# A change to a kernel

A Trainium2 kernel in raw Bass. Each change is traced through the code before it is run; then its result is given, and at the end why.

## The inputs

The reference program's inputs, by name, type and shape:

~~~text
L0_attn_x: float32 [4, 1024, 128]
L0_attn_time_decay: float32 [1, 1, 128]
L0_attn_time_first: float32 [1, 1, 128]
L0_attn_time_mix_k: float32 [1, 1, 128]
L0_attn_time_mix_v: float32 [1, 1, 128]
L0_attn_time_mix_r: float32 [1, 1, 128]
L0_attn_Wk: float32 [128, 128]
L0_attn_Wv: float32 [128, 128]
L0_attn_Wr: float32 [128, 128]
L0_attn_Wo: float32 [128, 128]
L0_ffn_w_gate: int32 [384, 128]
L0_ffn_w_up: int32 [384, 128]
L0_ffn_w_down: int32 [128, 384]
L1_attn_Wq: float32 [128, 128]
L1_attn_bq: float32 [128]
L1_attn_Wk: float32 [128, 128]
L1_attn_bk: float32 [128]
L1_attn_Wv: float32 [128, 128]
L1_attn_bv: float32 [128]
L1_attn_Wo: float32 [128, 128]
L1_attn_bo: float32 [128]
L1_ffn_ln_gamma: float32 [128]
L1_ffn_ln_beta: float32 [128]
L1_ffn_abel_w: float32 [128, 128]
L1_ffn_abel_b: float32 [128]
L1_ffn_moe_gate_w: float32 [128, 8]
L1_ffn_moe_gate_b: float32 [8]
L1_ffn_ew1: float32 [8, 128, 256]
L1_ffn_eb1: float32 [8, 256]
L1_ffn_ew2: float32 [8, 256, 128]
L1_ffn_eb2: float32 [8, 128]
L1_ffn_gens: float32 [3, 128, 128]
L1_ffn_gc_w: float32 [256, 1]
L1_ffn_gc_b: float32 [1]
~~~

## The kernel

This version passes the check below. Parts that the changes do not touch are left out, as marked.

~~~python
from contextlib import ExitStack
import concourse.bass as bass
from concourse import mybir
ALU = mybir.AluOpType
ACT = mybir.ActivationFunctionType
F32 = mybir.dt.float32
F16 = mybir.dt.float16
BF16 = mybir.dt.bfloat16
I32 = mybir.dt.int32
U32 = mybir.dt.uint32
AX = mybir.AxisListType
RMAX = bass.bass_isa.ReduceOp.max
# ... lines 13 to 27 left out
    before = [v for v in range(u) if MM1_BANK[v] == MM1_BANK[u]]
# ... lines 29 to 31 left out
def after(eng, sem, count):
    if isinstance(count, int) and count <= 0:
        return
    eng.wait_ge(sem, count)
# ... lines 36 to 45 left out
    def link(self, instruction, wait=None):
# ... lines 47 to 102 left out
def macaron_kernel(nc, ins, out):
# ... lines 104 to 108 left out
    E, _, EH = ins["L1_ffn_ew1"].shape
# ... lines 110 to 114 left out
    with ctx:
# ... lines 116 to 120 left out
        psum = ctx.enter_context(nc.psum_tensor("bank", [P, 8 * CH], F32))
        bank = [psum[:, i * CH:(i + 1) * CH] for i in range(8)]
# ... lines 123 to 183 left out
        arena = sb("arena", [P, 34600])
# ... lines 185 to 194 left out
        tm = Buffers()
        tm.XN = a.take([1 + 2 * CH])
        tm.PM = a.take([1 + 2 * CH])
        tm.SA = a.take([1 + 2 * CH])
        tm.SB = a.take([1 + 2 * CH])
        tm.d = a.take([2, CH])
        tm.rl = a.take([4, CH])
        tm.ex = a.take([8, CH])
        tm.f2v = a.take([CH])
        tm.e2v = a.take([CH])
        tm.n1 = a.take([CH])
        tm.n2 = a.take([CH])
        tm.num = a.take([CH])
        tm.ns = a.take([CH])
        tm.den = a.take([CH])
        tm.lnd = a.take([CH])
        tm.r0 = a.take([CH])
        tm.t = a.take([CH])
        tm.y0 = a.take([CH])
        tm.sr = a.take([2, CH])
        tm.y = a.take([2, CH])
# ... lines 216 to 237 left out
        mo = Buffers()
        mo.xn = a.take([CH])
        mo.xhi = a.take([2, CH], F16)
        mo.xlo = a.take([2, CH], F16)
        mo.wB = a.take([2, E, CH])
        mo.hw = a.take([4, CH])
        mo.hhi = a.take([8, CH], F16)
        mo.hlo = a.take([8, CH], F16)
        mo.ab = a.take([2, CH])
        mo.dm = a.take([CH])
        mo.r = a.take([CH])
        mo.lgs = a.take([TILES, E])
        mo.top = a.take([TILES, E])
        mo.topi = a.take([TILES, E], U32)
        mo.topf = a.take([TILES, E])
        mo.dtop = a.take([TILES])
        mo.th = a.take([TILES])
        mo.eq = a.take([2, TILES, E])
        mo.sum = a.take([TILES, E])
        mo.diff = a.take([TILES, E])
        mo.wd = a.take([TILES, E])
# ... lines 259 to 286 left out
        mo.wT = a.take([2, CH])
# ... lines 288 to 359 left out
        TM.ex = sem("mix_ex")
# ... lines 361 to 368 left out
        TM.e2v = sem("mix_e2v")
        TM.num = sem("mix_num")
# ... lines 371 to 383 left out
        MO.wpT = sem("moe_wpT")
        MO.wT = sem("moe_wT")
# ... lines 386 to 389 left out
        MO.wd = sem("moe_wd")
# ... lines 391 to 491 left out
        def _(sp):
# ... lines 493 to 531 left out
            def routes(c):
                sp.wait_ge(MO.wT, c + 1)
                for k in range(E // 2):
                    after(sp, MO.wB[k], 16 * c)
                sp.dma_start(wrows[c % 2], mo.wT[0:E, c % 2, :]).then_inc(MO.wd, 16)
                sp.wait_ge(MO.wd, 16 * (c + 1))
# ... lines 538 to 555 left out
        def _(pool):
# ... lines 557 to 592 left out
            def bias_parts():
# ... lines 594 to 598 left out
                for k in range(3):
# ... lines 600 to 602 left out
                    if k < 2:
                        chain.link(pool.tensor_tensor(sm.bias_left[:, k, :], left, sm.bias_part[:, k, :],
                                                      ALU.subtract))
# ... lines 606 to 635 left out
            def low_fold(blocks):
                for g in blocks:
                    pool.wait_ge(S0.fhi, g + 1)
                    pool.tensor_tensor(ew2lo[:, TILES * g:TILES * g + TILES, :].rearrange("p a b -> p (a b)"),
                                       sm.blkT[:, g, :],
                                       ew2hi[:, TILES * g:TILES * g + TILES, :].rearrange("p a b -> p (a b)"),
                                       ALU.subtract).then_inc(S0.flo, 1)
            def ahead(S, first, number):
# ... lines 644 to 648 left out
                if number == 3:
                    pool.wait_ge(S0.small2, 1)
                    pool.memset(mo.wT, 0.0)
            def ffn0(S, first, number):
                def step(i, p, lead, mid, lag):
                    if mid:
                        for j in range(HB if lead else HB - 1):
                            u = HB * p + j
                            pool.wait_ge(S.hhi, HB * i + j + 1)
                            pool.tensor_tensor(f0.hlo[:, u, :], f0.h[:, u % 2, :], f0.hhi[:, u, :],
                                               ALU.subtract).then_inc(S.hlo, 1)
                        if number == 3 and not lag:
# ... lines 661 to 664 left out
            def mixing(S, first, number):
                pool.wait_ge(S.init, 1)
                def step(i, p, far, lead, mid, lag):
                    o = p * CH
                    if mid:
# ... lines 670 to 677 left out
                        pool.tensor_tensor(tm.num, tm.n1, tm.e2v, ALU.add).then_inc(S.num, 1)
                        pool.wait_ge(S.num, 3 * i + 1)
                        pool.wait_ge(S.sr, i + 1)
                        pool.tensor_tensor(tm.ns, tm.num, tm.sr[:, p, :], ALU.mult).then_inc(S.num, 1)
                        pool.wait_ge(S.num, 3 * i + 2)
                        pool.wait_ge(S.dex, 2 * i + 2)
                        pool.tensor_tensor(tm.y0, tm.ns, tm.r0, ALU.mult).then_inc(S.num, 1)
                deep_pipeline(pool, first, NCH, step)
            def experts(S, first, number):
                def step(i, p, lead, mid, lag):
                    def low(u):
                        pool.wait_ge(S.hhi, NU * i + u + 1)
                        pool.tensor_tensor(mo.hlo[:, u % 8, :], mo.hw[:, u % 4, :], mo.hhi[:, u % 8, :],
                                           ALU.subtract).then_inc(S.hlo, 1)
# ... lines 692 to 736 left out
        def _(act):
# ... lines 738 to 773 left out
                        A(sm.R, bank[FOLD.m][:, 0:P], ACT.Copy).then_inc(S0.mt, 1)
            def fold_b():
                for g in range(NU // TILES):
                    act.wait_ge(S0.fm, g + 1)
                    A(ew2hi[:, TILES * g:TILES * g + TILES, :].rearrange("p a b -> p (a b)"),
                      bank[FOLD.out[g % 2]][:, :], ACT.Copy, scale=WS)
                    A(sm.blkT[:, g, :], bank[FOLD.out[g % 2]][:, :], ACT.Copy, scale=WS).then_inc(S0.fhi, 1)
                act.wait_ge(S0.fm, NU // TILES + 1)
                act.wait_ge(S0.consts, N_CONST)
                A(ebw[0:E, :], bank[FOLD.small][0:E, P:2 * P], ACT.Copy, scale=WS).then_inc(S0.fhi, 1)
            def normalise(c, zp, sem, first, number, tiles=range(TILES)):
                scale, bias = (rr, nbias2) if number in (4, 6) else (rstd, nbias)
                if tiles[0] == 0 and isinstance(c, int) and c < first + 3:
                    parts = (3, 4, 4) if number == 5 else (1, 2, 4)
                    act.wait_ge(LN.rstd, 4 * (number - 1) + parts[c - first])
                for t in tiles:
                    tile = tile_of(c - first, t, number)
                    last = A(Z[:, zp, t * P:(t + 1) * P], X[:, bass.ds(tile * P, P)], ACT.Identity,
                             bias=bias[:, bass.ds(tile, 1)], scale=scale[:, bass.ds(tile, 1)])
                if tiles[-1] == TILES - 1:
                    last.then_inc(sem, 1)
            def ahead(S, first, number):
                if number > 1:
                    normalise(first, 0, S.z, first, number)
            def ffn0(S, first, number):
                def step(i, p, lead, mid, lag):
                    def low(j):
                        act.wait_ge(S.h, HB * i + j + 1)
                        A(f0.hhi[:, HB * p + j, :], f0.h[:, (HB * p + j) % 2, :], ACT.Copy).then_inc(S.hhi, 1)
                    for j in range(HB):
                        if lead and mid and j == HB - 1:
                            act.wait_ge(S.tr, i + 2)
                            A(f0.xhi[:, 1 - p, :], bank[0][:, :], ACT.Copy).then_inc(S.xhi, 1)
                        if mid and not lead and j > 1:
                            low(j - 1)
                        if mid:
                            act.wait_ge(S.gu, HB * i + j + 1)
                            A(f0.sg[:, (HB * p + j) % 2, :], bank[1 + (HB * p + j) % 2][:, :], ACT.Silu,
                              scale=QSCALE).then_inc(S.sg, 1)
                        if lead and mid and j == 0:
                            normalise(i + 1, 1 - p, S.z, first, number)
                        if mid and j and (lead or j == 1):
                            low(j - 1)
                        if lag and j == 1:
                            act.wait_ge(S.down_mm, i)
                            A(f0.y, bank[5][:, :], ACT.Copy).then_inc(S.y, 1)
                        if lead and not mid and j == HB - 1:
                            act.wait_ge(S.tr, i + 2)
                            A(f0.xhi[:, 1 - p, :], bank[0][:, :], ACT.Copy).then_inc(S.xhi, 1)
                    if mid:
                        low(HB - 1)
                    if mid and not lag:
                        act.wait_ge(LN.rstd, 4 * number)
                pipeline(act, first, NCH, step, led=number == 1)
            def mixing(S, first, number):
                def step(i, p, far, lead, mid, lag):
                    n = 1 - p
                    def decays(m):
                        act.wait_ge(S.d, 2 * (i + 1) + m + 1)
                        for k, sign in enumerate((-1.0, 1.0) if m == 0 else (1.0, -1.0)):
                            A(tm.rl[:, 2 * m + k, :], tm.d[:, m, :], ACT.Relu, scale=sign).then_inc(S.rl, 1)
                        act.wait_ge(S.rl, 4 * (i + 1) + 2 * m + 2)
                        if m:
                            after(act, S.n12, 2 * i)
                        A(tm.ex[:, 4 * n + 2 * m:4 * n + 2 * m + 2, :], tm.rl[:, 2 * m:2 * m + 2, :], ACT.Exp,
                          scale=-1.0).then_inc(S.ex, 1)
                    if far and lead:
                        normalise(i + 2, p, S.z, first, number)
                    if lead:
                        act.preload_act_table_set("natural_log_exp_and_others")
                        decays(0)
                    if far:
                        act.wait_ge(S.tr, i + 3)
                        after(act, S.kv, 3 * (i + 2))
                        o = 1 + p * CH
                        A(tm.XN[:, o:o + CH], bank[0][:, :], ACT.Copy).then_inc(S.xn, 1)
# ... lines 850 to 855 stand in the diff
                        A(tm.lnd, tm.den, ACT.Ln).then_inc(S.dex, 1)
                        act.wait_ge(S.dex, 2 * i + 1)
                        A(tm.r0, tm.lnd, ACT.Exp, scale=-1.0).then_inc(S.dex, 1)
                    if mid and not lead:
                        fold_b()
                    if lead:
                        if lag:
                            act.wait_ge(S.num, 3 * i - 1)
                        act.wait_ge(S.kv, 3 * (i + 1) + 2)
                        A(tm.sr[:, n, :], bank[3 + 3 * n][:, :], ACT.Sigmoid).then_inc(S.sr, 1)
                deep_pipeline(act, first, NCH, step)
            def experts(S, first, number):
                def step(i, p, lead, mid, lag, onward):
                    def high(c, u):
                        act.wait_ge(S.hw, NU * c + u + 1)
                        after(act, S.mm2, NU * c + u - 7)
                        A(mo.hhi[:, u % 8, :], mo.hw[:, u % 4, :], ACT.Copy).then_inc(S.hhi, 1)
                    def copies(i):
                        act.wait_ge(S.tr, i + 2)
                        A(mo.xn, bank[6][:, :], ACT.Copy).then_inc(S.xn, 1)
                        A(mo.xhi[:, 1 - p, :], bank[6][:, :], ACT.Copy).then_inc(S.xhi, 1)
                    for u in range(NU):
                        if mid:
                            act.wait_ge(S.mm1, NU * i + u + 1)
                            A(bank[MM1_BANK[u]][:, :], bank[MM1_BANK[u]][:, :], ACT.Gelu, scale=1.0 / WS,
                              bias=eb1[:, u:u + 1]).then_inc(S.gelu, 1)
                            if u == 1 and not lag:
                                copies(i)
                            if u:
                                high(i, u - 1)
                        if lead and u == 2 and (lag or not mid):
                            copies(i)
                        if onward and u in (10, 11, 12, 15):
                            normalise(i + 2, p, S.z, first, number, [(10, 11, 12, 15).index(u)])
                        if lag and u == 9:
                            act.wait_ge(S.gate, i)
                            A(bank[6][:, :], bank[6][:, :], ACT.Tanh, scale=0.5, bias=gcbh[:, :]).then_inc(S.tg, 1)
                        if lead and u == 6:
                            act.wait_ge(S.dtop, i + 2)
                            A(mo.th, mo.dtop, ACT.Tanh, scale=0.5).then_inc(S.th, 1)
                        if mid and u == 13:
                            act.wait_ge(S.abel_mm, i + 1)
                            A(mo.ab[:, p, :], bank[7][:, :], ACT.Gelu, scale=1.0 / WS, bias=abel_b[:, :])\
                                .then_inc(S.abel, 1)
                    if mid:
                        high(i, NU - 1)
                    if mid and not lag:
                        act.wait_ge(LN.rstd, 4 * number)
                onward_pipeline(act, first, NCH, step)
            def flow(S, first, number):
                def turned_output(c):
                    act.wait_ge(S.oTp, c + 1)
                    after(act, S.out, c)
                    A(fl.oT, bank[4], ACT.Copy).then_inc(S.oT, 1)
                for i in range(-1, NCH + 1):
                    a, b, c = i + 1, i, i - 1
                    now = 0 <= b < NCH
                    if 1 <= c:
                        turned_output(c - 1)
                    if a < NCH:
                        act.wait_ge(S.tr, a + 1)
                        after(act, S.vp, a)
                        A(fl.xT, bank[1], ACT.Copy).then_inc(S.xT, 1)
                    if now:
                        act.wait_ge(S.pr2, b + 1)
                        A(fl.cum2, psum[:, 3 * CH:5 * CH], ACT.Copy).then_inc(S.snap2, 1)
                        act.preload_act_table_set("natural_log_exp_and_others")
                        act.wait_ge(S.con, b + 1)
                        A(fl.cs, fl.con[:, TILES * HEADS:2 * TILES * HEADS], ACT.Exp, scale=place_inv[:, b:b + 1])\
                            .then_inc(S.cs, 1)
                    if a < NCH:
                        act.wait_ge(S.qkp, a + 1)
                        after(act, S.qq, a - 1)
                        qk = fl.qk[:, a % 2, :].rearrange("p (s b c) -> p b s c", s=2, c=P)
                        for m in range(2):
                            A(qk[:, 2 * m:2 * m + 2, :, :], bank[1 + m].rearrange("p (b s c) -> p b s c", b=2, c=P),
# ... lines 932 to 957 left out
        def _(dve):
            TS, TT, STT = dve.tensor_scalar, dve.tensor_tensor, dve.scalar_tensor_tensor
            flat = "p a b -> p (a b)"
            halves = "p (a b) -> p a b"
            def setup():
# ... lines 963 to 966 left out
                STT(out=sm.rr[:, :, 0:P], in0=sm.G, scalar=1.0 / TAYLOR, in1=sm.ident3, op0=ALU.mult, op1=ALU.add)\
# ... lines 968 to 972 left out
                def low(k):
                    dve.wait_ge(S0.f0hi, k + 1)
                    TT(f0lo[:, k, :], bank[k][:, 0:HB * P], f0hi[:, k, :], ALU.subtract).then_inc(S0.f0lo, 1)
                for n, k in enumerate(range(TAYLOR - 1, 0, -1)):
                    for r in range(NROT):
                        dve.wait_ge(S0.hp, NROT * n + r + 1)
                        if k > 1:
                            STT(out=sm.rr[:, r, 0:P], in0=bank[5 + r][:, 0:P], scalar=1.0 / k,
# ... lines 981 to 993 left out
                for i in range(SQUARINGS):
                    for r in range(NROT):
                        dve.wait_ge(S0.loop_pe, NROT * i + r + 1)
                        STT(out=sm.rr[:, r, :], in0=sm.rr[:, r, :], scalar=2.0, in1=bank[5 + r][:, 0:2 * P],
# ... lines 998 to 1009 left out
                TT(f0.xlo[:, 0, :], bank[0][:, :], f0.xhi[:, 0, :], ALU.subtract).then_inc(FF.xlo, 1)
# ... lines 1011 to 1019 left out
                STT(out=ew1lo[:, :, :], in0=sm.ew1, scalar=gamma_s[:, 0:1], in1=ew1hi[:, :, :], op0=ALU.mult,
                    op1=ALU.subtract)
                STT(out=ablo[:, :], in0=sm.ab, scalar=gamma_s[:, 0:1], in1=abhi[:, :], op0=ALU.mult,
                    op1=ALU.subtract)
# ... lines 1024 to 1037 left out
                    last = dve.bn_stats(stats[:, bass.ds(tile, 1), :], X[:, bass.ds(tile * P, P)])
                last.then_inc(LN.bn, 1)
            norm_chain = Chain(dve, LN.dve)
            def variances(number, last):
                chunks = slice(NCH - 1, NCH) if last else slice(1 if number == 1 else 0, NCH - 1)
                dve.wait_ge(LN.bn, NCH * number - 1 - (not last))
                variance_of(chunks, number if number == 6 else 0, LN.var)
            def variance_of(chunks, number, sem):
                part = lambda whole: chunk_cols(whole, chunks, number)
                col = lambda k: part(stats[:, :, k:k + 1].rearrange("p t o -> p (t o)"))
                nm, m, v = part(nmean[:, :]), part(halfd[:, :]), part(var[:, :])
                link = norm_chain.link
                TT(m, col(1), col(4), ALU.subtract).then_inc(LN.dve, 1)
                TT(v, col(2), col(5), ALU.add).then_inc(LN.dve, 1)
                norm_chain.n += 2
                link(STT(out=nm, in0=col(1), scalar=-1.0, in1=col(4), op0=ALU.mult, op1=ALU.subtract))
                TS(nm, nm, 0.5, None, ALU.mult).then_inc(LN.dve, 1)
                norm_chain.n += 1
                link(STT(out=m, in0=m, scalar=0.25, in1=m, op0=ALU.mult, op1=ALU.mult))
                STT(out=v, in0=v, scalar=1.0 / P, in1=m, op0=ALU.mult, op1=ALU.add).then_inc(sem, 1)
            def ahead(S, first, number):
                if number > 1:
                    variances(number, True)
            def add_to_x(c, first, in0, scalar, sem, number=0):
                xc = X[:, bass.ds((c - first) * CH, CH)]
                if number in STRIDED:
                    xc = X4[:, :, bass.ds(c - first, 1), :]
                    in0 = in0.rearrange("p (b n c) -> p b n c", b=TILES, n=1)
                STT(out=xc, in0=in0, scalar=scalar, in1=xc, op0=ALU.mult, op1=ALU.add).then_inc(sem, 1)
            def finish_x(c, first, in0, scalar, sem, count):
                add_to_x(c, first, in0, scalar, sem)
                wait_apart(dve, sem, count)
                tile_stats(c - first)
            def ffn0(S, first, number):
                if first == 0:
                    dve.memset(spare[:, 1:2], 0.0).then_inc(S.x, CREDIT)
                def step(i, p, lead, mid, lag):
                    if lag and not mid:
                        variances(number + 1, False)
                    if mid:
                        for j in range(HB):
                            if lead and j == HB - 1:
                                dve.wait_ge(S.xhi, i + 2)
                                TT(f0.xlo[:, 1 - p, :], bank[0][:, :], f0.xhi[:, 1 - p, :], ALU.subtract)\
                                    .then_inc(S.xlo, 1)
                            u = (HB * p + j) % 2
                            dve.wait_ge(S.sg, HB * i + j + 1)
                            after(dve, S.hlo, HB * i + j - 1)
                            STT(out=f0.h[:, u, :], in0=bank[3 + u][:, :], scalar=QSCALE, in1=f0.sg[:, u, :],
                                op0=ALU.mult, op1=ALU.mult).then_inc(S.h, 1)
                    if mid and not lag and number == FOLD.stage:
                        fold_a()
                    if lead and not mid:
                        dve.wait_ge(S.xhi, i + 2)
                        TT(f0.xlo[:, 1 - p, :], bank[0][:, :], f0.xhi[:, 1 - p, :], ALU.subtract)\
                            .then_inc(S.xlo, 1)
                    if lag:
                        dve.wait_ge(S.down, i)
                        add_to_x(i - 1, first, bank[7][:, :], 0.5 * QSCALE, S.x)
                        if mid and not lead:
                            u = HB * p + HB - 1
                            dve.wait_ge(S.hhi, HB * i + HB)
                            dve.wait_ge(S.hlo, HB * i + HB - 1)
                            TT(f0.hlo[:, u, :], f0.h[:, u % 2, :], f0.hhi[:, u, :], ALU.subtract).then_inc(S.hlo, 1)
                        wait_apart(dve, S.x, i + CREDIT)
                        tile_stats(i - 1 - first)
                pipeline(dve, first, NCH, step, led=number == 1)
            def mixing(S, first, number):
                w, u = wneg[:, 0:1], tvec[:, 1:2]
                dve.memset(tm.XN[:, 0:1], 0.0)
                dve.memset(tm.PM[:, 0:1], FAR)
                dve.memset(tm.SA[:, 0:1], 0.0)
                dve.memset(tm.SB[:, 0:1], 0.0).then_inc(S.init, 1)
                dve.wait_ge(S.init, 1)
                dve.memset(spare[:, 1:2], 0.0).then_inc(S.x, CREDIT)
                def step(i, p, far, lead, mid, lag):
# ... lines 1114 to 1119 stand in the diff
                        dve.wait_ge(S.kv, 3 * (i + 1) + 1)
                        dve.tensor_tensor_scan(tm.PM[:, now], w.to_broadcast([P, CH]), k,
                                               tm.PM[:, c:c + 1] if n else FAR, ALU.add, ALU.max).then_inc(S.pm, 1)
                        dve.wait_ge(S.pm, i + 2)
                        after(dve, S.rl, 4 * (i + 1))
                        STT(out=tm.d[:, 0, :], in0=tm.PM[:, before], scalar=w, in1=k, op0=ALU.add,
                            op1=ALU.subtract).then_inc(S.d, 1)
                        STT(out=tm.d[:, 1, :], in0=k, scalar=u, in1=tm.PM[:, before], op0=ALU.add,
                            op1=ALU.subtract).then_inc(S.d, 1)
                    if lag:
# ... lines 1130 to 1139 stand in the diff
                        dve.wait_ge(S.kv, 3 * i + 3)
                        dve.wait_ge(S.ex, 2 * i + 1)
                        TT(tm.f2v, f2, v, ALU.mult).then_inc(S.f2v, 1)
                        dve.tensor_tensor_scan(tm.SB[:, now], f1, f2, tm.SB[:, o:o + 1] if p else 0.0,
                                               ALU.mult, ALU.add).then_inc(S.scans, 1)
                        dve.wait_ge(S.ex, 2 * i + 2)
                        TT(tm.e2v, e2, v, ALU.mult).then_inc(S.e2v, 1)
# ... lines 1147 to 1152 stand in the diff
                        dve.wait_ge(S.out, i)
                        finish_x(i - 1, first, bank[7][:, :], -1.0, S.x, i + CREDIT)
                deep_pipeline(dve, first, NCH, step)
            def experts(S, first, number):
                own = Chain(dve, S.own, 9)
                if first == 0:
                    dve.memset(spare[:, 1:2], 0.0).then_inc(S.x, CREDIT)
                ZADD = (8, 11, 12, 14)
                def step(i, p, lead, mid, lag):
                    if lag and not mid and number < 6:
                        variances(number + 1, False)
                    n = 1 - p
                    for u in range(NU):
                        if lag and u == 3:
                            dve.wait_ge(S.mm2, NU * i)
                            dve.wait_ge(S.abel, i)
                            STT(out=mo.dm, in0=bank[5][:, :], scalar=0.5 / WS, in1=mo.ab[:, n, :],
                                op0=ALU.mult, op1=ALU.subtract).then_inc(S.dm, 1)
                        if mid:
                            dve.wait_ge(S.gelu, NU * i + u + 1)
                            if u % (2 * EB) == 0:
                                dve.wait_ge(S.wB[u // (2 * EB)], 16 * i + 16)
                            after(dve, S.hlo, NU * i + u - 3)
                            TT(mo.hw[:, u % 4, :], bank[MM1_BANK[u]][:, :], mo.wB[:, p, u // EB, :], ALU.mult)\
                                .then_inc(S.hw, 1)
                        if lead and u == 3:
                            dve.wait_ge(S.xhi, i + 2)
                            TT(mo.xlo[:, n, :], bank[6][:, :], mo.xhi[:, n, :], ALU.subtract).then_inc(S.xlo, 1)
                        if lead and u in ZADD:
                            if u == ZADD[0]:
                                dve.wait_ge(S.z, i + 2)
                                if isinstance(i, int) and i < first + 1:
                                    dve.wait_ge(LN.rstd, 4 * number - (3 if i + 1 == first else 0))
                            k = tile_of(i + 1 - first, ZADD.index(u), number)
                            tile, c = X[:, bass.ds(k * P, P)], bass.ds(k, 1)
# ... lines 1188 to 1193 stand in the diff
                                op1=ALU.mult).then_inc(S.m, 1)
                            dve.wait_ge(S.m, i)
                            STT(out=mo.r, in0=bank[6][:, :], scalar=0.5, in1=mo.ab[:, n, :], op0=ALU.mult,
                                op1=ALU.add).then_inc(S.r, 1)
                        if lead and u == 4:
                            own.at(i + 1)
                            dve.wait_ge(S.logits, i + 2)
                            own.link(TT(mo.lgs, bank[7][:, 0:TILES * E].rearrange("p (t e) -> p t e", e=E),
                                        gate_b4[:, :, :], ALU.add), wait_apart)
                            for t in range(TILES):
                                last = dve.max(mo.top[:, t, :], mo.lgs[:, t, :])
                            own.link(last)
                            TT(mo.dtop.rearrange("p (t o) -> p t o", o=1), mo.top[:, :, 0:1], mo.top[:, :, 1:2],
                               ALU.subtract).then_inc(S.dtop, 1)
                            for t in range(TILES):
                                last = dve.max_index(mo.topi[:, t, :], mo.top[:, t, :], mo.lgs[:, t, :])
                            own.link(last)
                            own.link(dve.tensor_copy(mo.topf, mo.topi))
                        if lead and u == 6:
                            for m in range(2):
                                own.link(TT(mo.eq[:, m, :, :], iota8[:, :, :],
                                            mo.topf[:, :, m:m + 1].to_broadcast([P, TILES, E]), ALU.is_equal))
                            own.link(TT(mo.sum, mo.eq[:, 0, :, :], mo.eq[:, 1, :, :], ALU.add))
                            own.link(TT(mo.diff, mo.eq[:, 0, :, :], mo.eq[:, 1, :, :], ALU.subtract))
                        if lead and u == 7:
                            dve.wait_ge(S.th, i + 2)
                            share = mo.th.rearrange("p (t o) -> p t o", o=1).to_broadcast([P, TILES, E])
                            own.link(TT(mo.wd, mo.diff, share, ALU.mult))
                            own.close()
                            TT(mo.wd, mo.wd, mo.sum, ALU.add).then_inc(S.wpair, 1)
                        if lag and u == 13:
                            dve.wait_ge(S.rT, i)
                            dve.wait_ge(S.zadd, i)
                            if first == 0:
# ... lines 1228 to 1237 stand in the diff
                def turn(c, b):
                    for h in range(2):
                        n = 2 * (TILES * c + b) + h
                        dve.wait_ge(S.s, n + 1)
                        dve.wait_ge(S.qq, c + 1)
                        query = fl.qq[:, c % 2, b * P + h * P // 2:b * P + (h + 1) * P // 2]
                        query = query.rearrange("p (h o d) -> p h o d", d=HD, o=1)
                        TT(fl.prod[:, b % 2, h * CH:(h + 1) * CH].rearrange("p (h m d) -> p h m d", d=HD, m=HD),
                           bank[5 + h].rearrange("p (h m d) -> p h m d", d=HD, m=HD),
                           query.to_broadcast([P, HEADS // 2, HD, HD]), ALU.mult).then_inc(S.prod, 1)
                    dve.wait_ge(S.prod, 2 * (TILES * c + b) + 2)
                    after(dve, S.oTp, c - 1)
                    dve.tensor_reduce(fl.o1[:, c % 2, b * P:(b + 1) * P],
                                      fl.prod[:, b % 2, :].rearrange("p (x d) -> p x d", d=HD), AX.X, ALU.add)\
                        .then_inc(S.o1, 1)
                def row_dots(count, x, cum, out, sem_pr, sem):
                    STT(out=fl.pr, in0=x, scalar=FLOW_EPS, in1=cum, op0=ALU.add, op1=ALU.mult).then_inc(sem_pr, 1)
                    dve.wait_ge(sem_pr, count)
                    dve.tensor_reduce(out, fl.pr.rearrange("p (g d) -> p g d", d=HD), AX.X, ALU.add)\
                        .then_inc(sem, 1)
                def leave(c):
                    dve.wait_ge(S.out, c + 1)
                    add_to_x(c, first, bank[0], 1.0, S.x, number)
                    wait_apart(dve, S.x, c + 1)
                    tile_stats(c, number)
                dve.wait_ge(S0.place, 1)
                for i in range(-1, NCH + 1):
                    a, b, c = i + 1, i, i - 1
                    now = 0 <= b < NCH
                    if 0 <= c:
                        turn(c, 0)
                        turn(c, 1)
                    if 1 <= c:
                        leave(c - 1)
                    if b == NCH:
                        variances(number + 1, False)
                    if now:
                        dve.wait_ge(S.c2, b + 1)
                        row_dots(b + 1, fl.qk[:, b % 2, :], psum[:, 3 * CH:5 * CH], fl.con, S.pr2, S.con)
                    if 0 <= c:
                        turn(c, 2)
                    if now:
                        dve.wait_ge(S.ccp, b + 1)
                        dve.reciprocal(fl.rc, bank[3][:, 0:G]).then_inc(S.rc, 1)
                        dve.wait_ge(S.rc, b + 1)
                        after(dve, S.kc, b)
                        STT(out=fl.comp, in0=fl.cs, scalar=place[:, b:b + 1], in1=fl.rc, op0=ALU.mult, op1=ALU.mult)\
                            .then_inc(S.comp, 1)
                        dve.wait_ge(S.sa, b + 1)
                        dve.wait_ge(S.r1, b + 1)
                        after(dve, S.qq, b)
                        TT(fl.f, fl.r1[:, 0:G], fl.sa, ALU.mult).then_inc(S.f, 1)
                    if now and b:
                        dve.wait_ge(S.bd, b)
                        after(dve, S.oTp, b - 1)
                        TT(fl.bdm[:, b % 2, :].rearrange("p (b x) -> p b x", b=TILES),
                           bank[7].rearrange("p (b x) -> p b x", b=TILES),
                           blockones[:, :].rearrange("p (o x) -> p o x", o=1).to_broadcast([P, TILES, P]), ALU.mult)\
                            .then_inc(S.bdm, 1)
                    if a < NCH:
                        dve.wait_ge(S.c1, a + 1)
                        row_dots(a + 1, fl.qk[:, a % 2, :], psum[:, CH:3 * CH], fl.den, S.pr, S.den1)
                        dve.wait_ge(S.den1, a + 1)
                        after(dve, S.f, a)
                        dve.reciprocal(fl.r1, fl.den).then_inc(S.r1, 1)
                        dve.wait_ge(S.r1, a + 1)
                        after(dve, S.w2, a)
                        TS(fl.rn, fl.r1, place[:, a:a + 1], None, ALU.mult).then_inc(S.rn, 1)
                    if 0 <= c:
                        turn(c, 3)
                leave(NCH - 1)
            setup()
            stages(dve, ffn0, mixing, experts, flow, ahead)
        @block.tensor
        def _(pe):
# ... lines 1313 to 1393 left out
            def ffn0(S, first, number):
                def step(i, p, lead, mid, lag):
                    for j in range(HB):
# ... lines 1397 to 1406 left out
                        if lag and j == 1:
# ... lines 1408 to 1414 left out
                        if number == FOLD.stage and mid and not lag and j == 1:
# ... lines 1416 to 1418 left out
                    if lag:
# ... lines 1420 to 1425 left out
                pipeline(pe, first, NCH, step, led=number == 1)
            def mixing(S, first, number):
                pe.wait_ge(S.init, 1)
                def step(i, p, far, lead, mid, lag):
                    if mid and not lead:
                        pe.wait_ge(S.xn, NCH)
                        pe.wait_ge(S.d, 2 * NCH)
                        pe.wait_ge(S.sr, NCH)
                        pe.wait_ge(S.e2v, NCH - 1)
                        fold_a()
                    if far:
                        turn_chunk(Z, p, S.z, i + 3, S.tr)
                    if lag:
                        pe.wait_ge(S.y, i)
                        after(pe, S.x, i - 1 + CREDIT)
                        for t in range(TILES):
                            tok = slice(t * P, (t + 1) * P)
                            last = mm(bank[7][:, tok], tm.y[:, 1 - p, tok], woT[:, :], start=True, stop=True)
                        last.then_inc(S.out, 1)
                    if mid and not lead:
                        fold_b()
                    if far:
                        o = p * CH
                        pe.wait_ge(S.xn, i + 3)
                        for m in (0, 2, 1):
                            if mid and m == 0:
                                pe.wait_ge(S.d, 2 * (i + 1))
                            if mid and m == 2:
                                pe.wait_ge(S.sr, i + 1)
                            if mid and m == 1:
                                pe.wait_ge(S.e2v, i + 1)
                            to = bank[1 + 3 * p + m][:, :]
                            mm(to, wnow[:, m, :], tm.XN[:, o + 1:o + 1 + CH], start=True, stop=False)
                            mm(to, wlast[:, m, :], tm.XN[:, o:o + CH], start=False, stop=True).then_inc(S.kv, 1)
                deep_pipeline(pe, first, NCH, step)
            def experts(S, first, number):
                TAIL = {0: (10,), 1: (11, 12), 2: (13, 14), 3: (15,)}
                def step(i, p, lead, mid, lag):
                    n = 1 - p
                    def second(c, cp, u):
                        pe.wait_ge(S.hlo, NU * c + u + 1)
                        if u == 0:
                            after(pe, S.dm, c)
                            mm(bank[5][:, :], ebw[:, :], mo.wT[:, cp, :], start=True, stop=False,
                               skip_group_check=True)
                        three(bank[5][:, :], ew2hi[:, u, :], ew2lo[:, u, :], mo.hhi[:, u % 8, :],
                              mo.hlo[:, u % 8, :], start=False, stop=(u == NU - 1)).then_inc(S.mm2, 1)
                    for u in range(NU):
                        if mid:
                            if u == 0:
                                pe.wait_ge(S.xlo, i + 1)
                            after(pe, S.hw, NU * i + bank_free(u))
                            three(bank[MM1_BANK[u]][:, :], ew1hi[:, u, :], ew1lo[:, u, :], mo.xhi[:, p, :],
                                  mo.xlo[:, p, :]).then_inc(S.mm1, 1)
                        for v in TAIL.get(u, ()) if lag else ():
                            second(i - 1, n, v)
                        if mid and u >= SKEW:
                            second(i, p, u - SKEW)
                        if lead and u == 1:
                            after(pe, S.x, i)
                            turn_chunk(Z, n, S.z, i + 2, S.tr, 6)
                        if lag and u == 8:
                            pe.wait_ge(S.abel, i)
                            if lead:
                                pe.wait_ge(S.xlo, i + 2)
                            mm(bank[6][:, :], gate_ab[:, :], mo.ab[:, n, :], start=True, stop=False,
                               skip_group_check=True)
                            pe.wait_ge(S.dm, i)
                            mm(bank[6][:, :], gate_dm[:, :], mo.dm, start=False, stop=True,
                               skip_group_check=True).then_inc(S.gate, 1)
                        if lead and u == 3:
                            pe.wait_ge(S.xn, i + 2)
                            if mid:
                                pe.wait_ge(S.wT, i + 1)
                            after(pe, S.abel, i)
                            for t in range(TILES):
# ... lines 1502 to 1508 stand in the diff
                                last = tr(bank[6][:, tok], mo.r[:, tok], ident[:, :])
                            last.then_inc(S.rT, 1)
                        if lead and u == 10:
                            pe.wait_ge(S.wpair, i + 2)
                            for t in range(TILES):
                                last = tr(bank[7][0:E, t * P:(t + 1) * P], mo.wd[:, t, :], ident[:, :])
                            last.then_inc(S.wpT, 1)
                        if mid and u == 12:
                            if lead:
                                pe.wait_ge(S.wT, i + 2)
                            three(bank[7][:, :], abhi[:, :], ablo[:, :], mo.xhi[:, p, :], mo.xlo[:, p, :])\
                                .then_inc(S.abel_mm, 1)
                pipeline(pe, first, NCH, step)
            def flow(S, first, number):
                pe.wait_ge(S0.bias_rows, CH // (2 * P) + 2 * TILES)
                pe.wait_ge(S.init, 2)
                G = TILES * HEADS
                def tile(t):
                    return slice(t * P, (t + 1) * P)
                def add(dst, w, x, start, stop):
                    return mm(dst, w, x, start=start, stop=stop, skip_group_check=True)
                def states(c, b):
                    pe.wait_ge(S.kv, TILES * c + b + 1)
                    for h in range(2):
                        after(pe, S.prod, 2 * (TILES * c + b) + h - 1)
                        mm(bank[5 + h], until[:, :], fl.kv[:, b, h * CH:(h + 1) * CH], start=True, stop=True)\
                            .then_inc(S.s, 1)
                def running(to, x, carry):
                    for m in range(2):
                        add(bank[to + m], until[:, :], x[:, (1 - m) * CH:(2 - m) * CH], True, False)
                        last = add(bank[to + m], last_row[:, :], carry[:, m * CH:(m + 1) * CH], False, True)
                    return last
                def turned_output(c):
                    pe.wait_ge(S.o1, TILES * c + TILES)
                    pe.wait_ge(S.qqT, c + 1)
                    after(pe, S.bdm, c)
                    pe.wait_ge(S.pr2, min(c + 2, NCH))
                    pe.wait_ge(S.snap2, min(c + 2, NCH))
                    for t in range(TILES):
                        if c:
                            add(bank[4][:, tile(t)], fl.bdm[:, c % 2, tile(t)], fl.qqT[:, c % 2, tile(t)],
                                True, False)
                        last = add(bank[4][:, tile(t)], fl.o1[:, c % 2, tile(t)], ident[:, :], c == 0, True)
                    last.then_inc(S.oTp, 1)
                def project(c):
                    pe.wait_ge(S.oT, c + 1)
                    pe.wait_ge(S.v, min(c + 3, NCH))
                    add(bank[0], ones3[:, :], bias_rows[:, 2, :], True, False)
                    for t in range(TILES):
                        last = add(bank[0][:, tile(t)], fl.oT[:, tile(t)], fw[:, 3, :], False, t == TILES - 1)
                    last.then_inc(S.out, 1)
                for i in range(-1, NCH + 1):
                    a, b, c = i + 1, i, i - 1
                    now = 0 <= b < NCH
                    if 1 <= c:
                        turned_output(c - 1)
                    if 0 <= c:
                        states(c, 1)
                    if 1 <= c:
                        project(c - 1)
                    if a < NCH:
                        after(pe, S.pr, a)
                        after(pe, S.snap1, a)
                        turn_chunk(Z, a % 2, S.z, a + 1, S.tr, 1)
                    if now:
                        pe.wait_ge(S.w2, b + 1)
                        after(pe, S.snap2, b)
                        after(pe, S.qqT, b)
                        after(pe, S.oT, b - 1)
                        running(3, fl.w2, fl.cum2).then_inc(S.c2, 1)
                    if a < NCH:
                        pe.wait_ge(S.xT, a + 1)
                        for m in range(2):
                            add(bank[1 + m], ones3[:, :], bias_rows[:, 0, :], True, False)
                            for n in range(2):
# ... lines 1584 to 1650 left out
~~~

## The check

Each version is built for the chip and then run in the instruction-level simulator with its race detector on. The run must end, and the outputs must be finite and agree with the reference within bounds. A version can fail by a data race, a semaphore race, a deadlock, NaN or inf, wrong values, a read of memory that it has not written, or a refusal by the build. The simulator fills memory that was never written with NaN and refuses most reads of bytes that still belong to an earlier tile.

## Change 1, to the kernel above

~~~diff
--- before.py
+++ after.py
@@ -850,6 +850,7 @@
                     if lead:
                         decays(1)
                     if mid and not lead:
+                        act.preload_act_table_set("natural_log_exp_and_others")
                         fold_a()
                     if mid:
                         act.wait_ge(S.den, i + 1)
@@ -1114,6 +1115,11 @@
                     if lag and not mid:
                         variances(number + 1, False)
                     n, o = 1 - p, p * CH
+                    def gated():
+                        dve.wait_ge(S.t, i)
+                        dve.wait_ge(S.num, 3 * i)
+                        STT(out=tm.y[:, n, :], in0=tm.t, scalar=2.0, in1=tm.y0, op0=ALU.subtract, op1=ALU.mult)\
+                            .then_inc(S.y, 1)
                     if lead:
                         c = n * CH
                         k, before, now = bank[1 + 3 * n][:, :], slice(c, c + CH), slice(c + 1, c + 1 + CH)
@@ -1130,10 +1136,8 @@
                         dve.wait_ge(S.dex, 2 * i)
                         dve.wait_ge(S.den, i)
                         TT(tm.t, tm.den, tm.r0, ALU.mult).then_inc(S.t, 1)
-                        dve.wait_ge(S.t, i)
-                        dve.wait_ge(S.num, 3 * i)
-                        STT(out=tm.y[:, n, :], in0=tm.t, scalar=2.0, in1=tm.y0, op0=ALU.subtract, op1=ALU.mult)\
-                            .then_inc(S.y, 1)
+                        if lead or not mid:
+                            gated()
                     if mid:
                         f1, f2, e2 = (tm.ex[:, 4 * p + k, :] for k in (0, 1, 3))
                         v, now = bank[2 + 3 * p][:, :], slice(o + 1, o + 1 + CH)
@@ -1147,6 +1151,8 @@
                         dve.wait_ge(S.f2v, i + 1)
                         dve.tensor_tensor_scan(tm.SA[:, now], f1, tm.f2v, tm.SA[:, o:o + 1] if p else 0.0,
                                                ALU.mult, ALU.add).then_inc(S.scans, 1)
+                        if lag and not lead:
+                            gated()
                         dve.wait_ge(S.n12, 2 * i + 1)
                         TT(tm.den, tm.n2, e2, ALU.add).then_inc(S.den, 1)
                     if lag:
@@ -1188,6 +1194,10 @@
                             last = TS(tile, tile, keep[:, c], shift[:, c], ALU.mult, ALU.add)
                             if u == ZADD[-1]:
                                 last.then_inc(S.zadd, 1)
+                        if lead and u == 10:
+                            dve.wait_ge(S.wpT, i + 2)
+                            after(dve, S.wd, 16 * i)
+                            dve.tensor_copy(mo.wT[0:E, n, :], bank[7][0:E, :]).then_inc(S.wT, 1)
                         if lag and u == 10:
                             dve.wait_ge(S.tg, i)
                             STT(out=bank[6][:, :], in0=bank[6][:, :], scalar=1.0, in1=mo.dm, op0=ALU.add,
@@ -1228,10 +1238,6 @@
                                 finish_x(i - 1, first, bank[6][:, :], 0.5, S.x, i + CREDIT)
                             else:
                                 add_to_x(i - 1, first, bank[6][:, :], 0.5, S.x, number)
-                        if lead and u == 10:
-                            dve.wait_ge(S.wpT, i + 2)
-                            after(dve, S.wd, 16 * i)
-                            dve.tensor_copy(mo.wT[0:E, n, :], bank[7][0:E, :]).then_inc(S.wT, 1)
                 pipeline(dve, first, NCH, step)
             def flow(S, first, number):
                 G = TILES * HEADS
@@ -1502,7 +1508,7 @@
                                 last = mm(bank[7][:, t * E:(t + 1) * E], mo.xn[:, t * P:(t + 1) * P], gate_g[:, :],
                                           start=True, stop=True)
                             last.then_inc(S.logits, 1)
-                        if lag and u == 12:
+                        if lag and u == 13:
                             pe.wait_ge(S.r, i)
                             for t in range(TILES):
                                 tok = slice(t * P, (t + 1) * P)
~~~

### Trace

1. Hunks in order.
 - ACT mixing: a `preload_act_table_set` is added before `fold_a()` in the last mid step.
 - DVE mixing: the `tm.y` STT becomes `gated()` (reads `tm.t`, `tm.y0`; waits S.t, S.num; increments S.y).
 - DVE mixing, lag: `gated()` is called only `if lead or not mid`.
 - DVE mixing, mid: `if lag and not lead: gated()` stands after the SA scan.
 - DVE experts: the `mo.wT` copy (bank 7, S.wpT, S.wd, S.wT) now precedes the S.tg block of u == 10.
 - The old copy is removed.
 - PE experts: the `mo.r` transposes into bank 6 move from u == 12 to u == 13.

2. Preload. The step is i = NCH-1, where `lead` is false, so the usual preload is skipped. The set named is the one used elsewhere before `Exp`; the Trainium skill says it holds exp and ln, and that copy is filler in every set. `fold_a` shows a Copy, then Ln and Exp follow. No buffer or semaphore is touched, so this closes.

3. Is `gated()` run exactly once per chunk? Lag, mid and lead: in the lag block. Lag without mid (i = NCH): in the lag block. Lag and mid without lead (i = NCH-1): in the mid block only. S.y therefore still reaches NCH, one per chunk.

4. Deadlock at i = NCH-1? `gated` waits `S.num, 3 * i`, whose last increment is pool's y0 for chunk i-1, needing `S.dex` 2i. DVE itself already waited `S.dex, 2 * i` for `tm.t`. Pool's chunk i work comes later. PE waits `S.y, i` after `fold_a()`, whose printed waits are S.xn, S.d, S.sr and `S.e2v, NCH - 1`; none needs the delayed y. ACT's printed `fold_a` precedes its S.den wait and PE's fold_a precedes its S.y wait, so both can meet without y. The fold bodies are partly left out, but their place relative to S.y on PE is unchanged. DVE's `S.out, i` wait stays after `gated`.

5. Can the delay let `tm.t`, `tm.y0` or `tm.y` be overwritten? Pool writes the next y0 after `S.dex, 2 * i + 2`; that needs Ln, which waits `S.den, i + 1`, and the den TT is issued on DVE after `gated`. DVE is strict FIFO by the Trainium skill, and its semaphore increment belongs to an instruction behind the STT. `tm.den` and `tm.r0` were consumed by the earlier `tm.t` TT, with `S.t, i` waited inside `gated`. `tm.y[:, n]` was last read by PE for chunk i-3; DVE waited `S.out` i-1 in the previous step, which covers it. Closed.

6. The wT copy: does its earlier place make a cycle? For a middle step, wpT i+2 needs PE's u == 10 transposes, which need `S.wpair` from DVE u == 7. PE before that needs S.dm (DVE u == 3), S.abel i and hw counts below unit 10; DVE has issued hw 10. None needs S.m or S.r. `S.wd, 16 * i` concerns routes(i-1), released by wT i. At i = -1 the wd wait vanishes and wpT 1 suffices.

7. Copy hazards. `mo.wT` buffer n was read for chunk i-1 by the bias matmul at its u = 0; DVE passed `S.mm2, NU * i` at u == 3. The DMA read is covered by wd. In a middle step bank 7 is next rewritten after the copy at PE u == 12, after `S.wT, i + 2`. At the last mid step that wait is absent, yet PE met wT NCH in the step before. The S.tg block behind the copy still has its own wait before bank 6.

8. PE transposes at u == 13. DVE reaches `S.rT, i` after hw 13, which needs gelu 13 and mm1 13. PE issues mm1 13 before the moved block; its `bank_free` count concerns earlier units, all multiplied by then. `second(i, p, 13 - SKEW)` needs hlo of an earlier unit, made by ACT and pool without rT. `S.r, i` comes from DVE u == 10. No cycle.

9. Does abel_mm, now ahead of the r wait, expose something? ACT overwrites `mo.ab[:, p]`, last read by DVE's r STT of step i-1. PE waited `S.r` i-1 in step i-1 before its transposes, so abel_mm of step i follows it. PE's gate matmul on that buffer also precedes in order. The bank 7 abel read of chunk i-1 is covered by `S.abel, i` at u == 8.

10. Bank 6 between u 12 and 13: no printed PE or ACT access falls there. DVE's final read waits rT, and the next turn into bank 6 has `after(pe, S.x, i)`. `mo.r` is rewritten a step later, after rT was waited.

11. No fault was found. The riskiest access is the postponed read of `tm.y0` in the last mid step, closed by the den TT behind it and pool's `S.dex, 2 * i + 2`. The forecast is a pass; the left-out fold bodies are the remaining doubt.

Verdict before the run: it passes the check (chance of passing: 90 in 100).

### Result

The version failed with a data race.

~~~text
RaceCondition: Single-core race (core 0)
WRITE(arena) without proper synchronization with prior op READ(arena) which is Pool instruction #132, but this WRITE is only synchronized with Pool instructions through #130.
Prior Instruction I-588 :  PL TensorTensor wait:S[mix_e2v]>=7 out=[dt.float32@arena_set+13316:[[34600, 128], [1, 512]]] in=[dt.float32@arena_set+12292:[[34600, 128], [1, 512]], dt.float32@arena_set+11780:[[34600, 128], [1, 512]]] op=AluOpType.add  update:S[mix_num]++1
Current Instruction I-5052 : DVE TensorTensor wait:S[mix_ex]>=16 out=[dt.float32@arena_set+11780:[[34600, 128], [1, 512]]] in=[dt.float32@arena_set+10756:[[34600, 128], [1, 512]], dt.float32@bank_set+2560:[[4096, 128], [1, 512]]] op=AluOpType.mult  update:S[mix_e2v]++1
~~~

## Trying a fix

The message pairs Pool's `tm.num` add, a read of `tm.e2v` after mix_e2v >= 7 (chunk 6), with DVE's next `tm.e2v` write after mix_ex >= 16, which is `2 * i + 2` at i = 7. Pool is proved done only through #130, and the read is #132. Before the change, DVE waited `S.num, 3 * i`, that is 21, in the lag block, ahead of this write. The line `if lead or not mid:` moved that wait into `gated()` after the SA scan in the last mid step. The waits left, `S.dex, 2 * i` and `S.den, i`, do not need the add. Step 5 checked only `tm.t`, `tm.y0` and `tm.y`. The repair must order the write after the add of chunk i-1, increment 3(i-1)+1 = `3 * i - 2`, here 19. A wait just before the write suffices and leaves `gated()` late; waiting for 21 there is unnecessary.

~~~diff
--- before.py
+++ after.py
@@ -1148,4 +1148,6 @@
                                                ALU.mult, ALU.add).then_inc(S.scans, 1)
                         dve.wait_ge(S.ex, 2 * i + 2)
+                        if lag and not lead:
+                            dve.wait_ge(S.num, 3 * i - 2)
                         TT(tm.e2v, e2, v, ALU.mult).then_inc(S.e2v, 1)
                         dve.wait_ge(S.f2v, i + 1)
~~~

Count 19 is exactly the add that reads `tm.e2v` for chunk 6, so the write follows it. Of DVE, Pool's add needs only work issued in earlier steps, and the old code waited for 21 even sooner, so no cycle arises. The SA and SB slices of chunks 6 and 7 are disjoint. The den TT still follows `gated()`. The remaining risk is a race hidden in the experts reorderings or left-out fold bodies. Chance of passing: 88 in 100.

The patched version passed the check.

The run confirms that ordering the `tm.e2v` write after Pool's add closes the race; the patched version was not run on a chip. The patch cures the fault and adds no later order than needed. It gives up the overlap of that write, and of the SA scan behind it, with the add in the last mid step, and `gated()` stays late. "Step 5 checked only" is too narrow: step 5 also treated `tm.den` and `tm.r0`. That Pool's add needs, of DVE, only earlier work rests partly on left-out lines. No other printed place shows the slip.

## Why change 1 failed

The rule, from the message and the code: a write must be ordered after every earlier read of its bytes on another engine. Before the change, the lag block's wait on S.num guarded `tm.y0` and, unstated, the single buffer `tm.e2v`. On a chip harm is possible: the Trainium skill's overview calls unsynchronised access by independent engines a real hazard. How often it would strike is not run.

The trace in hindsight. Step 5 went wrong. It asked whether the delay could "let `tm.t`, `tm.y0` or `tm.y` be overwritten", and looked besides at `tm.den` and `tm.r0`: the operands of the moved STT and of the TT that feeds it. It assumed that the moved wait served no other instruction. Between its old and new place stand the writes of `tm.f2v`, `tm.SB`, `tm.e2v` and `tm.SA`; no step tested `tm.e2v`. For `tm.r0`, step 5 also left out Pool's read of it in the `tm.y0` multiply. That read is safe, because `gated()` waits `S.num, 3 * i` before the den TT that ACT's next write of `tm.r0` needs.

Pool's printed `pool.tensor_tensor(tm.num, tm.n1, tm.e2v, ALU.add)` shows the reader. `tm.e2v = a.take([CH])` shows a single buffer for all chunks, and `TT(tm.e2v, e2, v, ALU.mult)` has only S.kv and S.ex waits printed before it in the failing version's mid block.

Step 11 is false in finding no fault and in naming the read of `tm.y0` as the riskiest access, and its remaining doubt, the fold bodies, was not where the fault lay. The patched version passed with the experts hunks of steps 6 to 10 left in place, so the run does not contradict those steps.

To carry over. When a wait moves later on an engine, list every instruction that it used to precede and no longer does. Check the bytes that each one writes for earlier readers and writers, on its own engine too, and the bytes that each one reads for their writer, not only the operands of the instruction that moved with the wait. An access that another wait still orders is safe.
